# A change to a kernel

A Trainium2 kernel in Tile. Each change is traced through the code before it is run; then its result is given, and at the end why.

## The kernel

This version passes the check below.

~~~python
from contextlib import ExitStack
import numpy as np
import concourse.bass as bass
import concourse.tile as tile
from concourse import mybir
from concourse._compat import with_exitstack
F32 = mybir.dt.float32
BF16 = mybir.dt.bfloat16
I32 = mybir.dt.int32
AF = mybir.ActivationFunctionType
ALU = mybir.AluOpType
AX = mybir.AxisListType
PSUM = bass.MemoryType.PSUM
P = 128
S = 256
D = 256
G = 2
T = G * S
NT = T // P
CH, CD = 16, 16
FH, FD = 8, 64
INNER = FH * FD
HID = int(D * 4 * 2 / 3)
NJ = (HID + P - 1) // P
DEPTH = 2
WINDOW = 128
QK_SCALE = 8.0
BIG = 2.0**100
C_ID = 0
C_MASK = C_ID + P
C_IOTA = C_MASK + 3 * P
C_SEL = C_IOTA + S
C_ONE = C_SEL + 8
C_COLS = C_ONE + 2
def shape_constants():
    misc = np.zeros((P, C_COLS), np.float32)
    misc[:, C_ID : C_ID + P] = np.eye(P, dtype=np.float32)
    q, k = np.arange(P)[:, None], np.arange(P)[None, :]
    own = np.where(k > q, -BIG, 0.0)
    before = np.where(q > k, -BIG, 0.0)
    misc[:, C_MASK : C_MASK + 3 * P] = np.concatenate([own, before, own], 1)
    misc[:, C_IOTA : C_IOTA + S] = np.arange(S, dtype=np.float32)
    p = np.arange(P)
    misc[:, C_ONE] = np.where(p % 32 == CD, 1.0, 0.0)
    misc[:, C_ONE + 1] = np.where(p % 32 == CD + 1, 1.0, 0.0)
    for i in range(8):
        misc[CD * i : CD * i + CD, C_SEL + i] = 1.0
    half = np.arange(0, FD, 2, dtype=np.float32)
    inv = (1.0 / np.float32(10000.0) ** (half / np.float32(FD))).astype(np.float32)
    t = np.arange(S, dtype=np.float32)
    freqs = t[:, None] * inv[None, :]
    freqs = np.concatenate([freqs, freqs], 1)
    base = ((half + np.float32(0.4 * FD)) / np.float32(1.4 * FD)).astype(np.float32)
    power = (t - S // 2) / np.float32(WINDOW // 2)
    scale = base[None, :] ** power[:, None]
    scale = np.concatenate([scale, scale], 1)
    cos, sin = np.cos(freqs), np.sin(freqs)
    sin = np.concatenate([-sin[:, : FD // 2], sin[:, FD // 2 :]], 1)
    rope = np.stack(
        [cos * scale * QK_SCALE, sin * scale * QK_SCALE, cos / scale, sin / scale], 1
    )
    return misc, np.ascontiguousarray(rope.astype(np.float32))
@with_exitstack
def tile_kernel(ctx: ExitStack, tc: tile.TileContext, a: dict, out: bass.AP):
    nc = tc.nc
    x, f = a["x"], a["fside_BxSxS_0"]
    B = x.shape[0]
    NG = B // G
    const = ctx.enter_context(tc.tile_pool(name="const", bufs=1))
    w2k = ctx.enter_context(tc.tile_pool(name="w2k", bufs=12))
    w15 = ctx.enter_context(tc.tile_pool(name="w15", bufs=8))
    w4k = ctx.enter_context(tc.tile_pool(name="w4k", bufs=11))
    w8k = ctx.enter_context(tc.tile_pool(name="w8k", bufs=1))
    small = ctx.enter_context(tc.tile_pool(name="small", bufs=4))
    ps = ctx.enter_context(tc.tile_pool(name="ps", bufs=1, space=PSUM))
    banks = {"sc": 4, "mm": 3, "av": 1}
    ncol = iter(range(1 << 30))
    def sb2(shape):
        return w2k.tile(shape, F32, tag="t2", name=f"t2_{next(ncol)}")
    def sb15():
        return w15.tile([P, 3, P], F32, tag="e3", name=f"e3_{next(ncol)}")
    def sb4(shape):
        return w4k.tile(shape, F32, tag="t4", name=f"t4_{next(ncol)}")
    def sb8(shape):
        return w8k.tile(shape, F32, tag="t8", name=f"t8_{next(ncol)}")
    def sm(shape, tag, bufs=4):
        return small.tile(shape, F32, tag=tag, name=f"{tag}_{next(ncol)}", bufs=bufs)
    def bank(tag, shape=(P, 512)):
        return ps.tile(
            list(shape), F32, tag=tag, name=f"{tag}_{next(ncol)}", bufs=banks[tag]
        )
    turn = iter(range(1 << 30))
    def evacuate(dst, src):
        if next(turn) % 2:
            nc.vector.tensor_copy(dst, src)
        else:
            nc.scalar.copy(dst, src)
    def ld(dst, src):
        nc.sync.dma_start(out=dst, in_=src)
    def load_sequence(n):
        t = [sb2([P, 2, D]) for _ in range(2)]
        for dst, src in zip(t, (f, x)):
            ld(dst, src[n].rearrange("(t p) d -> p t d", p=P))
        return t
    misc = const.tile([P, C_COLS], F32, name="misc")
    ld(misc, a["c_misc"])
    loaded = {0: load_sequence(0)}
    ident = misc[:, C_ID : C_ID + P]
    mask = misc[:, C_MASK : C_MASK + 3 * P]
    sel = misc[:, C_SEL : C_SEL + 8]
    mean_w = const.tile([P, P], F32, name="mean_w")
    nc.vector.memset(mean_w, 1.0 / D)
    minus_half = const.tile([P, 2 * FH], F32, name="minus_half")
    nc.vector.memset(minus_half, -0.5)
    wq = const.tile([P, 2, D], F32, name="wq")
    ld(wq, a["L0_cond_Wq"].rearrange("(c p) e -> p c e", p=P))
    wk = const.tile([P, 2, D], F32, name="wk")
    ld(wk, a["L0_cond_Wk"].rearrange("(c p) e -> p c e", p=P))
    wv = const.tile([P, 2, D], F32, name="wv")
    ld(wv, a["L0_cond_Wv"].rearrange("(c p) e -> p c e", p=P))
    wo = const.tile([P, 2, D], F32, name="wo")
    ld(wo, a["L0_cond_Wo"].rearrange("(c p) e -> p c e", p=P))
    bv = const.tile([P, D], F32, name="bv")
    ld(bv, a["L0_cond_bv"].partition_broadcast(P))
    lens_i = const.tile([B, 1], I32, name="lens_i")
    ld(lens_i, a["itok_B_18_1004"].rearrange("(b c) -> b c", c=1))
    lens = const.tile([B, 1], F32, name="lens")
    nc.vector.tensor_copy(lens, lens_i)
    iota = sb2([B, S])
    ld(iota, a["c_misc"][0:B, C_IOTA : C_IOTA + S])
    behind = const.tile([B, S], F32, name="behind")
    nc.vector.tensor_scalar(behind, iota, lens, -BIG, ALU.is_ge, ALU.mult)
    with nc.allow_non_contiguous_dma(reason="vectors, once"):
        def column(src, name, cols):
            t = const.tile([P, cols], F32, name=name)
            ld(t, src.rearrange("(c p) -> p c", p=P))
            return t
        bo = column(a["L0_cond_bo"], "bo", 2)
        b_prev = column(a["L0_cond_b_prev"].rearrange("a b d -> (a b d)"), "b_prev", 2)
        b_self = column(a["L0_cond_b_self"].rearrange("a b d -> (a b d)"), "b_self", 2)
        bq = column(a["L0_cond_bq"], "bq", 2)
        bk = column(a["L0_cond_bk"], "bk", 2)
        lg, lb, b2, b1 = [], [], [], []
        full = HID // P
        for l in range(DEPTH):
            lg.append(column(a["L0_ffn_ln_g"][l], f"lg{l}", 2))
            lb.append(column(a["L0_ffn_ln_b"][l], f"lb{l}", 2))
            b2.append(column(a["L0_ffn_b2"][l], f"b2{l}", 2))
            t = const.tile([P, 2, NJ], F32, name=f"b1{l}")
            nc.vector.memset(t, 0.0)
            for i in range(2):
                v = a["L0_ffn_b1"][l, i * HID : (i + 1) * HID]
                ld(t[:, i, 0:full], v[0 : full * P].rearrange("(c p) -> p c", p=P))
                if HID > full * P:
                    ld(
                        t[0 : HID - full * P, i, full : full + 1],
                        v[full * P : HID].rearrange("(p c) -> p c", c=1),
                    )
            b1.append(t)
    pb = bank("mm")
    for n, (w, b) in enumerate(((wq, b_self), (wk, b_self), (wk, b_prev))):
        for j in range(2):
            for c in range(2):
                nc.tensor.matmul(
                    pb[:, 2 * n + j : 2 * n + j + 1],
                    lhsT=w[:, c, j * P : (j + 1) * P],
                    rhs=b[:, c : c + 1],
                    start=(c == 0),
                    stop=(c == 1),
                )
    bias_q = const.tile([P, 2], F32, name="bias_q")
    nc.vector.tensor_tensor(bias_q, pb[:, 0:2], bq, ALU.add)
    bias_ks = const.tile([P, 2], F32, name="bias_ks")
    nc.vector.tensor_tensor(bias_ks, pb[:, 2:4], bk, ALU.add)
    bias_kp = const.tile([P, 2], F32, name="bias_kp")
    nc.vector.tensor_tensor(bias_kp, pb[:, 4:6], bk, ALU.add)
    qh = const.tile([P, G, 4, S], F32, name="qh")
    kh = const.tile([P, G, 4, S], F32, name="kh")
    vh = const.tile([P, G, 2, CH, 32], F32, name="vh")
    for t, col in ((qh, 0), (kh, 1)):
        nc.gpsimd.tensor_copy(
            t.rearrange("p b g t -> p (b g t)"),
            misc[:, C_ONE + col : C_ONE + col + 1].to_broadcast([P, 4 * T]),
        )
    nc.gpsimd.memset(vh, 0.0)
    nc.gpsimd.memset(vh[:, :, :, :, CD : CD + 1], 1.0)
    rope0 = sb2([P, 2, 4, FD])
    ld(rope0, a["c_rope"].rearrange("(t p) j d -> p t j d", p=P))
    wqkv, wout, w1, w2, rope = [], [], [], [], []
    for l in range(DEPTH):
        t = const.tile([P, 2, 3 * INNER], F32, name=f"wqkv{l}")
        ld(t, a["L0_ffn_wqkv"][l].rearrange("(c p) e -> p c e", p=P))
        wqkv.append(t)
        t = const.tile([P, INNER // P, D], F32, name=f"wout{l}")
        ld(t, a["L0_ffn_wo"][l].rearrange("(c p) e -> p c e", p=P))
        wout.append(t)
        t = const.tile([P, 2, 2 * HID], F32, name=f"w1{l}")
        ld(t, a["L0_ffn_w1"][l].rearrange("(c p) e -> p c e", p=P))
        w1.append(t)
        t = const.tile([P, NJ, D], F32, name=f"w2{l}")
        ld(t[:, 0:full, :], a["L0_ffn_w2"][l, 0 : full * P].rearrange("(c p) e -> p c e", p=P))
        if HID > full * P:
            ld(t[0 : HID - full * P, full, :], a["L0_ffn_w2"][l, full * P : HID])
        w2.append(t)
        r = const.tile([P, 2, 4, FD], F32, name=f"rope{l + 1}")
        h = FD // 2
        for n, name in enumerate(("q_scale", "k_scale")):
            sc = small.tile([P, FD], F32, tag="qks", name=f"{name}{l}", bufs=2)
            ld(sc, a[f"L0_ffn_{name}"][l].partition_broadcast(P))
            for t in range(2):
                nc.vector.tensor_tensor(
                    r[:, t, 2 * n, :], rope0[:, t, 2 * n, :], sc, ALU.mult
                )
                for to, of in ((slice(0, h), slice(h, FD)), (slice(h, FD), slice(0, h))):
                    nc.vector.tensor_tensor(
                        r[:, t, 2 * n + 1, to], rope0[:, t, 2 * n + 1, to], sc[:, of], ALU.mult
                    )
        rope.append(r)
        pb = bank("mm", (P, 2, NJ))
        for i in range(2):
            for j in range(NJ):
                m = min(P, HID - j * P)
                e0 = i * HID + j * P
                for c in range(2):
                    nc.tensor.matmul(
                        pb[:m, i, j : j + 1],
                        lhsT=w1[l][:, c, e0 : e0 + m],
                        rhs=lb[l][:, c : c + 1],
                        start=(c == 0),
                        stop=(c == 1),
                    )
        for j0, j1 in ((0, full), (full, NJ)):
            m = min(P, HID - j0 * P)
            part = b1[l][:m, :, j0:j1]
            nc.vector.tensor_tensor(part, part, pb[:m, :, j0:j1], ALU.add)
    stream = [const.tile([P, 2, G, S + 1], F32, name=f"stream{i}") for i in range(2)]
    for t in stream:
        nc.vector.memset(t[:, :, :, 0:1], 0.0)
    THIN, DENSE = 0, 1
    def projected(w, j, src):
        pm = bank("mm", (P, S))
        for c in range(2):
            nc.tensor.matmul(
                pm,
                lhsT=w[:, c, j * P : (j + 1) * P],
                rhs=src[:, c, :],
                start=(c == 0),
                stop=(c == 1),
            )
        return pm
    def turned_tiles(src):
        dst = sb2([P, 2, S])
        pt = bank("sc", (P, 2, S))
        for c in range(2):
            for t in range(2):
                nc.tensor.transpose(
                    pt[:, c, t * P : (t + 1) * P], src[:, t, c * P : (c + 1) * P], ident
                )
        evacuate(dst, pt)
        return dst
    def prepared(p, b, kept):
        n = G * p + b
        ft, xt = loaded.pop(n)
        if n + 1 < B:
            loaded[n + 1] = load_sequence(n + 1)
        for i in range(4):
            r = 32 * i + CD
            ld(
                kh[r : r + 1, b, :, :],
                behind[n : n + 1, :].unsqueeze(1).to_broadcast([1, 4, S]),
            )
        yield THIN, 0.65
        fT = turned_tiles(ft)
        yield THIN, 0.65
        xT = turned_tiles(xt)
        qc, kc, prod = sb2([P, 2, S]), sb2([P, 2, S]), sb2([P, 2, S])
        def spread(dst, src):
            for m in range(8):
                r = 32 * (m % 4)
                ld(dst[r : r + CD, b, m // 4 :: 2, :], src[CD * m : CD * m + CD, :, :])
        for j in range(2):
            yield DENSE, 0.86
            pm = projected(wq, j, fT)
            nc.scalar.activation(qc[:, j, :], pm, AF.Identity, bias=bias_q[:, j : j + 1])
        spread(qh, qc)
        for j in range(2):
            yield DENSE, 0.86
            pm = projected(wk, j, xT)
            nc.scalar.activation(kc[:, j, :], pm, AF.Identity, bias=bias_kp[:, j : j + 1])
        spread(kh, kc)
        for j in range(2):
            yield DENSE, 0.86
            pm = projected(wk, j, fT)
            nc.vector.scalar_tensor_tensor(
                prod[:, j, :], pm, bias_ks[:, j : j + 1], qc[:, j, :], ALU.add, ALU.mult
            )
        vs = sb2([P, 2, D])
        for t in range(2):
            yield DENSE, 1.72
            pm = bank("mm")
            for i, src in enumerate((xT, fT)):
                for c in range(2):
                    nc.tensor.matmul(
                        pm[:, i * D : (i + 1) * D],
                        lhsT=src[:, c, t * P : (t + 1) * P],
                        rhs=wv[:, c, :],
                        start=(c == 0),
                        stop=(c == 1),
                    )
            nc.vector.tensor_tensor(
                vh[:, b, t, :, 0:CD],
                pm[:, 0:D].rearrange("p (h d) -> p h d", h=CH),
                bv.rearrange("p (h d) -> p h d", h=CH),
                ALU.add,
            )
            nc.vector.tensor_tensor(vs[:, t, :], pm[:, D : 2 * D], bv, ALU.add)
        yield THIN, 1.2
        pf = bank("mm", (P, 2, CH))
        for t in range(2):
            for j in range(2):
                nc.tensor.matmul(
                    pf[:, t, 8 * j : 8 * j + 8],
                    lhsT=prod[:, j, t * P : (t + 1) * P],
                    rhs=sel,
                    start=True,
                    stop=True,
                )
        nself = sm([P, 2, CH], "nself", 2)
        nc.vector.tensor_scalar(nself, pf, -0.25, None, ALU.mult)
        kept[b] = vs, nself
    def attended(p, b, kept, res):
        vs, nself = kept.pop(b)
        mx = sm([P, 2, CH], "mx", 2)
        for h0 in range(0, CH, 2):
            yield THIN, 0.45
            sc = [bank("sc", (P, 2, S)) for _ in range(2)]
            for t in range(2):
                for n in range(2):
                    g, r = (h0 + n) // 4, 32 * ((h0 + n) % 4)
                    nc.tensor.matmul(
                        sc[n][:, t, :],
                        lhsT=qh[r : r + CD + 1, b, g, t * P : (t + 1) * P],
                        rhs=kh[r : r + CD + 1, b, g, :],
                        start=True,
                        stop=True,
                    )
            for n in range(2):
                nc.vector.tensor_reduce(mx[:, :, h0 + n], sc[n], AX.X, ALU.max)
        nm = sm([P, 2, CH], "nm", 2)
        nc.vector.scalar_tensor_tensor(nm, mx, -0.25, nself, ALU.mult, ALU.min)
        es = sm([P, 2, CH], "es", 2)
        nc.gpsimd.tensor_tensor(es, nm, nself, ALU.subtract)
        nc.scalar.activation(es, es, AF.Exp)
        yield THIN, 0.4
        pt = bank("sc", (P, 2, P))
        for t in range(2):
            nc.tensor.transpose(pt[0:CH, t, :], nm[:, t, :], ident)
        rows = sm([CH, S], "rows", 1)
        nc.scalar.activation(
            rows, pt[0:CH].rearrange("h t q -> h (t q)"), AF.Copy, scale=4.0
        )
        for i in range(4):
            r = 32 * i + CD + 1
            ld(qh[r : r + 1, b, :, :], rows[i::4, :])
        oh = sb4([P, 4, S])
        def weights(g):
            eT = []
            for h0 in range(0, 4, 2):
                sc = [bank("sc", (P, 2, S)) for _ in range(2)]
                for k in range(2):
                    for n in range(2):
                        r = 32 * (h0 + n)
                        nc.tensor.matmul(
                            sc[n][:, k, :],
                            lhsT=kh[r : r + CD + 2, b, g, k * P : (k + 1) * P],
                            rhs=qh[r : r + CD + 2, b, g, :],
                            start=True,
                            stop=True,
                        )
                for n in range(2):
                    e = sb2([P, 2, S])
                    nc.scalar.activation(e, sc[n], AF.Exp, scale=0.25)
                    eT.append(e)
            return eT
        def weighed(g, eT):
            acc = bank("av", (P, S))
            for k in range(2):
                for i in range(4):
                    nc.tensor.matmul(
                        acc[32 * i : 32 * i + 32, :],
                        lhsT=vh[:, b, k, 4 * g + i, :],
                        rhs=eT[i][:, k, :],
                        start=(k == 0),
                        stop=(k == 1),
                    )
            evacuate(oh[:, g, :], acc)
        eT = {}
        for g in range(5):
            if g < 4:
                yield THIN, 0.9
                eT[g] = weights(g)
            if g:
                yield THIN, 0.9
                weighed(g - 1, eT.pop(g - 1))
        at = sb2([P, 2, D])
        for t in range(2):
            yield THIN, 0.65
            pt = bank("sc", (P, 4, P))
            for g in range(4):
                nc.tensor.transpose(pt[:, g, :], oh[:, g, t * P : (t + 1) * P], ident)
            o = pt.rearrange("p g (i r) -> p (g i) r", r=32)
            den = sm([P, CH], "den")
            nc.vector.tensor_tensor(den, o[:, :, CD], es[:, t, :], ALU.add)
            nc.vector.reciprocal(den, den)
            tv = sb2([P, CH, CD])
            nc.gpsimd.tensor_tensor(
                tv,
                vs[:, t, :].rearrange("p (h d) -> p h d", h=CH),
                es[:, t, :].unsqueeze(2).to_broadcast([P, CH, CD]),
                ALU.mult,
            )
            nc.vector.tensor_tensor(tv, tv, o[:, :, 0:CD], ALU.add)
            nc.gpsimd.tensor_tensor(
                at[:, t, :].rearrange("p (h d) -> p h d", h=CH),
                tv,
                den.unsqueeze(2).to_broadcast([P, CH, CD]),
                ALU.mult,
            )
        yield THIN, 0.65
        aT = turned_tiles(at)
        for e in range(2):
            yield DENSE, 0.86
            pm = projected(wo, e, aT)
            nc.scalar.activation(
                res[:, e, b, 1:], pm, AF.Identity, bias=bo[:, e : e + 1]
            )
    def attention(l, res):
        def shifted(c, t):
            b, w = divmod(t, 2)
            return res[:, c, b, 1 - c + w * P : 1 - c + (w + 1) * P]
        v, qT, kT, raws = {}, {}, {}, {}
        def projections(t):
            b, w = divmod(t, 2)
            if w == 0:
                v[b], qT[b], kT[b] = sb4([P, 2, FH, FD]), sb4([P, 4, S]), sb4([P, 4, S])
            raws[t] = raw = sb4([P, 2, FH, FD])
            ss = sm([P, 2, FH], "ss")
            for j in range(3):
                yield DENSE, 1.72
                pm = bank("mm", (P, FH, FD))
                for c in range(2):
                    nc.tensor.matmul(
                        pm,
                        lhsT=shifted(c, t),
                        rhs=wqkv[l][:, c, j * INNER : (j + 1) * INNER],
                        start=(c == 0),
                        stop=(c == 1),
                    )
                if j == 2:
                    nc.scalar.copy(v[b][:, w], pm)
                    continue
                sq = sb2([P, FH, FD])
                nc.scalar.activation(sq, pm, AF.Square)
                nc.vector.tensor_reduce(ss[:, j, :], sq, AX.X, ALU.add)
                h = FD // 2
                cos, sin = rope[l][:, w, 2 * j, :], rope[l][:, w, 2 * j + 1, :]
                nc.vector.tensor_tensor(
                    raw[:, j], pm, cos.unsqueeze(1).to_broadcast([P, FH, FD]), ALU.mult
                )
                rot = sb2([P, FH, FD])
                for to, of in ((slice(0, h), slice(h, FD)), (slice(h, FD), slice(0, h))):
                    nc.vector.tensor_tensor(
                        rot[:, :, to],
                        pm[:, :, of],
                        sin[:, to].unsqueeze(1).to_broadcast([P, FH, h]),
                        ALU.mult,
                    )
                nc.gpsimd.tensor_tensor(raw[:, j], raw[:, j], rot, ALU.add)
            nc.vector.tensor_scalar(ss, ss, 1e-24, None, ALU.max)
            nc.gpsimd.tensor_tensor(
                ss.rearrange("p j h -> p (j h)"),
                ss.rearrange("p j h -> p (j h)"),
                minus_half,
                ALU.pow,
            )
            for j in range(2):
                nc.gpsimd.tensor_tensor(
                    raw[:, j],
                    raw[:, j],
                    ss[:, j, :].unsqueeze(2).to_broadcast([P, FH, FD]),
                    ALU.mult,
                )
        def turns(t):
            b, w = divmod(t, 2)
            raw = raws.pop(t)
            for j, dst in ((0, qT[b]), (1, kT[b])):
                yield THIN, 0.65
                pt = bank("sc", (P, 4, P))
                flat = raw[:, j].rearrange("p h d -> p (h d)")
                for c in range(4):
                    nc.tensor.transpose(pt[:, c, :], flat[:, c * P : (c + 1) * P], ident)
                evacuate(dst[:, :, w * P : (w + 1) * P], pt)
        oT = sb8([P, 4, T])
        def scores(item):
            b, c = item
            sc = [bank("sc", (P, 3 * P)) for _ in range(2)]
            for w in range(2):
                for i in range(2):
                    r = FD * i
                    nc.tensor.matmul(
                        sc[i][:, w * P : (2 * w + 1) * P],
                        lhsT=qT[b][r : r + FD, c, w * P : (w + 1) * P],
                        rhs=kT[b][r : r + FD, c, 0 : (w + 1) * P],
                        start=True,
                        stop=True,
                    )
            nm = sm([P, 2, 2], "nmf")
            den = sm([P, 2, 2], "denf")
            es = []
            for i in range(2):
                e = sb15()
                for w in range(2):
                    flat = e[:, w : 2 * w + 1, :].rearrange("p k q -> p (k q)")
                    nc.vector.tensor_tensor_reduce(
                        out=flat,
                        in0=sc[i][:, w * P : (2 * w + 1) * P],
                        in1=mask[:, w * P : (2 * w + 1) * P],
                        scale=-1.0,
                        scalar=3.0e38,
                        op0=ALU.add,
                        op1=ALU.min,
                        accum_out=nm[:, i, w : w + 1],
                    )
                for w in range(2):
                    flat = e[:, w : 2 * w + 1, :].rearrange("p k q -> p (k q)")
                    nc.scalar.activation(
                        flat,
                        flat,
                        AF.Exp,
                        bias=nm[:, i, w : w + 1],
                        scale=-1.0,
                        accum_out=den[:, i, w : w + 1],
                    )
                es.append(e)
            nc.vector.reciprocal(den, den)
            for i in range(2):
                for w in range(2):
                    flat = es[i][:, w : 2 * w + 1, :].rearrange("p k q -> p (k q)")
                    nc.vector.tensor_scalar(flat, flat, den[:, i, w : w + 1], None, ALU.mult)
            return es
        def turned(es):
            eTs = []
            for e in es:
                pt = bank("sc", (P, 3, P))
                for k in range(3):
                    nc.tensor.transpose(pt[:, k, :], e[:, k, :], ident)
                eT = sb15()
                evacuate(eT, pt)
                eTs.append(eT)
            return eTs
        def weighed(item, eTs):
            b, c = item
            acc = bank("av", (P, S))
            for k, w, tile_, start in (
                (slice(0, 2), slice(0, S), 0, True),
                (slice(2, 3), slice(P, S), 1, False),
            ):
                for i in range(2):
                    r = FD * i
                    nc.tensor.matmul(
                        acc[r : r + FD, w],
                        lhsT=v[b][:, tile_, 2 * c + i, :],
                        rhs=eTs[i][:, k, :].rearrange("p k q -> p (k q)"),
                        start=start,
                        stop=not start,
                    )
            evacuate(oT[:, c, b * S : (b + 1) * S], acc)
        for t in range(3):
            yield from projections(t)
        yield from turns(0)
        yield from turns(1)
        yield from projections(3)
        items = [(b, c) for b in range(G) for c in range(4)]
        es, eTs = {}, {}
        for s in range(len(items) + 2):
            if s < len(items):
                if s == 4:
                    yield from turns(2)
                    yield from turns(3)
                yield THIN, 0.65
                es[s] = scores(items[s])
            if 0 <= s - 1 < len(items):
                yield THIN, 1.0
                eTs[s - 1] = turned(es.pop(s - 1))
            if 0 <= s - 2 < len(items):
                yield THIN, 0.65
                weighed(items[s - 2], eTs.pop(s - 2))
        for e in range(2):
            yield DENSE, 3.44
            pm = bank("mm", (P, G, S))
            for c in range(4):
                nc.tensor.matmul(
                    pm.rearrange("p b s -> p (b s)"),
                    lhsT=wout[l][:, c, e * P : (e + 1) * P],
                    rhs=oT[:, c, :],
                    start=(c == 0),
                    stop=(c == 3),
                )
            nc.vector.tensor_tensor(res[:, e, :, 1:], res[:, e, :, 1:], pm, ALU.add)
    def feedforward(l, res):
        shifted = [res[:, c, :, 1 - c : 1 - c + S] for c in range(2)]
        yield DENSE, 1.72
        pm = bank("mm", (P, G, S))
        for c in range(2):
            nc.tensor.matmul(pm, lhsT=mean_w, rhs=shifted[c], start=(c == 0), stop=(c == 1))
        cen, sq = sb4([P, 2, T]), sb4([P, 2, T])
        for c in range(2):
            nc.vector.tensor_tensor(
                cen[:, c, :].rearrange("p (b s) -> p b s", b=G), shifted[c], pm, ALU.subtract
            )
            nc.scalar.activation(sq[:, c], cen[:, c], AF.Square)
        yield THIN, 2.3
        pv = bank("mm", (P, NT))
        for t in range(NT):
            for c in range(2):
                nc.tensor.matmul(
                    pv[:, t : t + 1],
                    lhsT=sq[:, c, t * P : (t + 1) * P],
                    rhs=mean_w[:, 0:1],
                    start=(c == 0),
                    stop=(c == 1),
                )
        rstd = sm([P, NT], "rstd", 2)
        nc.vector.tensor_scalar(rstd, pv, 1e-5, None, ALU.add)
        nc.gpsimd.tensor_tensor(rstd, rstd, minus_half[:, 0:NT], ALU.pow)
        yield THIN, 0.65
        pr = bank("mm")
        for t in range(NT):
            nc.tensor.transpose(
                pr[:, t * P : (t + 1) * P], rstd[:, t : t + 1].to_broadcast([P, P]), ident
            )
        hl = sb4([P, 2, T])
        for c in range(2):
            nc.vector.scalar_tensor_tensor(
                hl[:, c, :], cen[:, c, :], lg[l][:, c : c + 1], pr, ALU.mult, ALU.mult
            )
        def half(i, j):
            m = min(P, HID - j * P)
            pm = bank("mm")
            for c in range(2):
                e0 = i * HID + j * P
                nc.tensor.matmul(
                    pm[:m, :],
                    lhsT=w1[l][:, c, e0 : e0 + m],
                    rhs=hl[:, c, :],
                    start=(c == 0),
                    stop=(c == 1),
                )
            return m, pm
        run = NJ // 2
        for j0 in range(0, NJ, run):
            acts = []
            for j in range(j0, j0 + run):
                yield DENSE, 1.72
                m, pm = half(1, j)
                act = sb2([P, T])
                nc.scalar.activation(
                    act[:m, :], pm[:m, :], AF.Gelu, bias=b1[l][:m, 1, j : j + 1]
                )
                acts.append(act)
            for j in range(j0, j0 + run):
                yield DENSE, 1.72
                m, pm = half(0, j)
                act = acts[j - j0]
                nc.vector.scalar_tensor_tensor(
                    act[:m, :], pm[:m, :], b1[l][:m, 0, j : j + 1], act[:m, :], ALU.add, ALU.mult
                )
            for e in range(2):
                yield DENSE, 2.58
                y = bank("mm", (P, G, S))
                for j in range(j0, j0 + run):
                    m = min(P, HID - j * P)
                    nc.tensor.matmul(
                        y.rearrange("p b s -> p (b s)"),
                        lhsT=w2[l][:m, j, e * P : (e + 1) * P],
                        rhs=acts[j - j0][:m, :],
                        start=(j == j0),
                        stop=(j == j0 + run - 1),
                    )
                part = res[:, e, :, 1:]
                if j0:
                    nc.vector.tensor_tensor(part, part, y, ALU.add)
                else:
                    nc.vector.scalar_tensor_tensor(
                        part, y, b2[l][:, e : e + 1], part, ALU.add, ALU.add
                    )
    def finish(p, res):
        for b in range(G):
            n = G * p + b
            ot = sb2([P, 2, D])
            ld(ot, x[n].rearrange("(t p) d -> p t d", p=P))
            yield THIN, 0.65
            pt = bank("sc", (P, 2, D))
            for w in range(2):
                for c in range(2):
                    nc.tensor.transpose(
                        pt[:, w, c * P : (c + 1) * P],
                        res[:, c, b, 1 + w * P : 1 + (w + 1) * P],
                        ident,
                    )
            nc.vector.tensor_tensor(ot, ot, pt, ALU.add)
            nc.scalar.dma_start(out=out[n].rearrange("(t p) d -> p t d", p=P), in_=ot)
    def group(p):
        res = stream[p % 2]
        kept = {}
        for b in range(G):
            yield from prepared(p, b, kept)
        for b in range(G):
            yield from attended(p, b, kept, res)
        for l in range(DEPTH):
            yield from attention(l, res)
            yield from feedforward(l, res)
        yield from finish(p, res)
    HALF, SLACK, SHARE, MEMORY = 108.0, 8.0, 0.5, 3.0
    active = []
    started, filled = 0, SHARE
    while started < NG or active:
        if started < NG and len(active) < 2 and (not active or active[0][2] >= HALF * started):
            gen = group(started)
            active.append([gen, next(gen), HALF * started])
            started += 1
        pick = min(active, key=lambda g: g[2])
        if len(active) == 2:
            other = active[1 - active.index(pick)]
            want = DENSE if filled < SHARE else THIN
            if other[2] - pick[2] < SLACK and pick[1][0] != want and other[1][0] == want:
                pick = other
        kind, cost = pick[1]
        keep = MEMORY / (MEMORY + cost)
        filled = keep * filled + (1 - keep) * kind
        pick[2] += cost
        pick[1] = next(pick[0], None)
        if pick[1] is None:
            active.remove(pick)
_INS = [
    "x", "fside_BxSxS_0", "itok_B_18_1004",
    "L0_cond_Wq", "L0_cond_bq", "L0_cond_Wk", "L0_cond_bk", "L0_cond_Wv", "L0_cond_bv",
    "L0_cond_Wo", "L0_cond_bo", "L0_cond_b_prev", "L0_cond_b_self",
    "L0_ffn_wqkv", "L0_ffn_q_scale", "L0_ffn_k_scale", "L0_ffn_wo", "L0_ffn_ln_g", "L0_ffn_ln_b",
    "L0_ffn_w1", "L0_ffn_b1", "L0_ffn_w2", "L0_ffn_b2",
]
def kernel(**inputs):
    import concourse.bacc as _bacc
    from concourse.bass_utils import run_bass_kernel_spmd as _run
    nc = _bacc.Bacc("TRN2", target_bir_lowering=False, num_devices=1)
    given = {name: np.ascontiguousarray(inputs[name]) for name in _INS}
    given["c_misc"], given["c_rope"] = shape_constants()
    arrays, args = {}, {}
    for name, v in given.items():
        arrays[f"in_{name}_dram"] = v
        args[name] = nc.dram_tensor(
            f"in_{name}_dram", v.shape, mybir.dt.from_np(v.dtype), kind="ExternalInput"
        ).ap()
    out = nc.dram_tensor("out_0_dram", given["x"].shape, F32, kind="ExternalOutput").ap()
    with tile.TileContext(nc) as tc:
        tile_kernel(tc, args, out)
    r = _run(nc, [arrays], core_ids=[0])
    return r.results[0]["out_0_dram"]
~~~

## The check

Each version is built for the chip and then run in the instruction-level simulator with its race detector on. The run must end, and the outputs must be finite and agree with the reference within bounds. A version can fail by a data race, a semaphore race, a deadlock, NaN or inf, wrong values, a read of memory that it has not written, or a refusal by the build. The simulator fills memory that was never written with NaN and refuses most reads of bytes that still belong to an earlier tile. Tile gives a tile its slot at its first write; tiles of one tag take their slots in the order in which the code first writes them, while other ready work may be reordered; a deadlock over slots is found when the kernel is built.

## Change 1, to the kernel above

~~~diff
--- before.py
+++ after.py
@@ -69,8 +69,7 @@
     const = ctx.enter_context(tc.tile_pool(name="const", bufs=1))
     w2k = ctx.enter_context(tc.tile_pool(name="w2k", bufs=12))
     w15 = ctx.enter_context(tc.tile_pool(name="w15", bufs=8))
-    w4k = ctx.enter_context(tc.tile_pool(name="w4k", bufs=11))
-    w8k = ctx.enter_context(tc.tile_pool(name="w8k", bufs=1))
+    w4k = ctx.enter_context(tc.tile_pool(name="w4k", bufs=13))
     small = ctx.enter_context(tc.tile_pool(name="small", bufs=4))
     ps = ctx.enter_context(tc.tile_pool(name="ps", bufs=1, space=PSUM))
     banks = {"sc": 4, "mm": 3, "av": 1}
@@ -81,8 +80,6 @@
         return w15.tile([P, 3, P], F32, tag="e3", name=f"e3_{next(ncol)}")
     def sb4(shape):
         return w4k.tile(shape, F32, tag="t4", name=f"t4_{next(ncol)}")
-    def sb8(shape):
-        return w8k.tile(shape, F32, tag="t8", name=f"t8_{next(ncol)}")
     def sm(shape, tag, bufs=4):
         return small.tile(shape, F32, tag=tag, name=f"{tag}_{next(ncol)}", bufs=bufs)
     def bank(tag, shape=(P, 512)):
@@ -104,7 +101,7 @@
         return t
     misc = const.tile([P, C_COLS], F32, name="misc")
     ld(misc, a["c_misc"])
-    loaded = {0: load_sequence(0)}
+    loaded = {n: load_sequence(n) for n in range(G)}
     ident = misc[:, C_ID : C_ID + P]
     mask = misc[:, C_MASK : C_MASK + 3 * P]
     sel = misc[:, C_SEL : C_SEL + 8]
@@ -261,17 +258,15 @@
     def prepared(p, b, kept):
         n = G * p + b
         ft, xt = loaded.pop(n)
-        if n + 1 < B:
-            loaded[n + 1] = load_sequence(n + 1)
         for i in range(4):
             r = 32 * i + CD
             ld(
                 kh[r : r + 1, b, :, :],
                 behind[n : n + 1, :].unsqueeze(1).to_broadcast([1, 4, S]),
             )
-        yield THIN, 0.65
+        yield THIN, 0.5, 0.0
         fT = turned_tiles(ft)
-        yield THIN, 0.65
+        yield THIN, 0.5, 0.0
         xT = turned_tiles(xt)
         qc, kc, prod = sb2([P, 2, S]), sb2([P, 2, S]), sb2([P, 2, S])
         def spread(dst, src):
@@ -279,24 +274,24 @@
                 r = 32 * (m % 4)
                 ld(dst[r : r + CD, b, m // 4 :: 2, :], src[CD * m : CD * m + CD, :, :])
         for j in range(2):
-            yield DENSE, 0.86
+            yield DENSE, 0.86, 0.0
             pm = projected(wq, j, fT)
             nc.scalar.activation(qc[:, j, :], pm, AF.Identity, bias=bias_q[:, j : j + 1])
         spread(qh, qc)
         for j in range(2):
-            yield DENSE, 0.86
+            yield DENSE, 0.86, 0.0
             pm = projected(wk, j, xT)
             nc.scalar.activation(kc[:, j, :], pm, AF.Identity, bias=bias_kp[:, j : j + 1])
         spread(kh, kc)
         for j in range(2):
-            yield DENSE, 0.86
+            yield DENSE, 0.86, 0.0
             pm = projected(wk, j, fT)
             nc.vector.scalar_tensor_tensor(
                 prod[:, j, :], pm, bias_ks[:, j : j + 1], qc[:, j, :], ALU.add, ALU.mult
             )
         vs = sb2([P, 2, D])
         for t in range(2):
-            yield DENSE, 1.72
+            yield DENSE, 1.72, 0.0
             pm = bank("mm")
             for i, src in enumerate((xT, fT)):
                 for c in range(2):
@@ -314,7 +309,7 @@
                 ALU.add,
             )
             nc.vector.tensor_tensor(vs[:, t, :], pm[:, D : 2 * D], bv, ALU.add)
-        yield THIN, 1.2
+        yield THIN, 0.8, 0.0
         pf = bank("mm", (P, 2, CH))
         for t in range(2):
             for j in range(2):
@@ -328,30 +323,30 @@
         nself = sm([P, 2, CH], "nself", 2)
         nc.vector.tensor_scalar(nself, pf, -0.25, None, ALU.mult)
         kept[b] = vs, nself
-    def attended(p, b, kept, res):
-        vs, nself = kept.pop(b)
+    def largest(b, kept):
+        vs, nself = kept[b]
         mx = sm([P, 2, CH], "mx", 2)
-        for h0 in range(0, CH, 2):
-            yield THIN, 0.45
-            sc = [bank("sc", (P, 2, S)) for _ in range(2)]
+        for g in range(4):
+            yield THIN, 1.1, 0.5
+            sc = [bank("sc", (P, 2, S)) for _ in range(4)]
             for t in range(2):
-                for n in range(2):
-                    g, r = (h0 + n) // 4, 32 * ((h0 + n) % 4)
-                    nc.tensor.matmul(
-                        sc[n][:, t, :],
+                for i in range(4):
+                    r = 32 * i
+                    nc.tensor.matmul(
+                        sc[i][:, t, :],
                         lhsT=qh[r : r + CD + 1, b, g, t * P : (t + 1) * P],
                         rhs=kh[r : r + CD + 1, b, g, :],
                         start=True,
                         stop=True,
                     )
-            for n in range(2):
-                nc.vector.tensor_reduce(mx[:, :, h0 + n], sc[n], AX.X, ALU.max)
+            for i in range(4):
+                nc.vector.tensor_reduce(mx[:, :, 4 * g + i], sc[i], AX.X, ALU.max)
         nm = sm([P, 2, CH], "nm", 2)
         nc.vector.scalar_tensor_tensor(nm, mx, -0.25, nself, ALU.mult, ALU.min)
         es = sm([P, 2, CH], "es", 2)
         nc.gpsimd.tensor_tensor(es, nm, nself, ALU.subtract)
         nc.scalar.activation(es, es, AF.Exp)
-        yield THIN, 0.4
+        yield THIN, 0.4, 3.0
         pt = bank("sc", (P, 2, P))
         for t in range(2):
             nc.tensor.transpose(pt[0:CH, t, :], nm[:, t, :], ident)
@@ -362,25 +357,26 @@
         for i in range(4):
             r = 32 * i + CD + 1
             ld(qh[r : r + 1, b, :, :], rows[i::4, :])
+        kept[b] = vs, es
+    def attended(b, kept):
         oh = sb4([P, 4, S])
         def weights(g):
+            sc = [bank("sc", (P, 2, S)) for _ in range(4)]
+            for k in range(2):
+                for i in range(4):
+                    r = 32 * i
+                    nc.tensor.matmul(
+                        sc[i][:, k, :],
+                        lhsT=kh[r : r + CD + 2, b, g, k * P : (k + 1) * P],
+                        rhs=qh[r : r + CD + 2, b, g, :],
+                        start=True,
+                        stop=True,
+                    )
             eT = []
-            for h0 in range(0, 4, 2):
-                sc = [bank("sc", (P, 2, S)) for _ in range(2)]
-                for k in range(2):
-                    for n in range(2):
-                        r = 32 * (h0 + n)
-                        nc.tensor.matmul(
-                            sc[n][:, k, :],
-                            lhsT=kh[r : r + CD + 2, b, g, k * P : (k + 1) * P],
-                            rhs=qh[r : r + CD + 2, b, g, :],
-                            start=True,
-                            stop=True,
-                        )
-                for n in range(2):
-                    e = sb2([P, 2, S])
-                    nc.scalar.activation(e, sc[n], AF.Exp, scale=0.25)
-                    eT.append(e)
+            for i in range(4):
+                e = sb2([P, 2, S])
+                nc.scalar.activation(e, sc[i], AF.Exp, scale=0.25)
+                eT.append(e)
             return eT
         def weighed(g, eT):
             acc = bank("av", (P, S))
@@ -397,14 +393,15 @@
         eT = {}
         for g in range(5):
             if g < 4:
-                yield THIN, 0.9
+                yield THIN, 1.1, 0.5
                 eT[g] = weights(g)
             if g:
-                yield THIN, 0.9
+                yield THIN, 1.1, 0.5 if g < 4 else 2.5
                 weighed(g - 1, eT.pop(g - 1))
-        at = sb2([P, 2, D])
+        vs, es = kept[b]
+        kept[b] = at = sb2([P, 2, D])
         for t in range(2):
-            yield THIN, 0.65
+            yield THIN, 0.5, 1.0
             pt = bank("sc", (P, 4, P))
             for g in range(4):
                 nc.tensor.transpose(pt[:, g, :], oh[:, g, t * P : (t + 1) * P], ident)
@@ -426,15 +423,16 @@
                 den.unsqueeze(2).to_broadcast([P, CH, CD]),
                 ALU.mult,
             )
-        yield THIN, 0.65
-        aT = turned_tiles(at)
+    def conditioned(b, kept, res):
+        yield THIN, 0.5, 5.0
+        aT = turned_tiles(kept.pop(b))
         for e in range(2):
-            yield DENSE, 0.86
+            yield DENSE, 0.86, 0.0 if e else 1.5
             pm = projected(wo, e, aT)
             nc.scalar.activation(
                 res[:, e, b, 1:], pm, AF.Identity, bias=bo[:, e : e + 1]
             )
-    def attention(l, res):
+    def attention(l, res, ahead):
         def shifted(c, t):
             b, w = divmod(t, 2)
             return res[:, c, b, 1 - c + w * P : 1 - c + (w + 1) * P]
@@ -446,7 +444,7 @@
             raws[t] = raw = sb4([P, 2, FH, FD])
             ss = sm([P, 2, FH], "ss")
             for j in range(3):
-                yield DENSE, 1.72
+                yield DENSE, 1.72, 0.5
                 pm = bank("mm", (P, FH, FD))
                 for c in range(2):
                     nc.tensor.matmul(
@@ -494,13 +492,13 @@
             b, w = divmod(t, 2)
             raw = raws.pop(t)
             for j, dst in ((0, qT[b]), (1, kT[b])):
-                yield THIN, 0.65
+                yield THIN, 0.5, 1.0
                 pt = bank("sc", (P, 4, P))
                 flat = raw[:, j].rearrange("p h d -> p (h d)")
                 for c in range(4):
                     nc.tensor.transpose(pt[:, c, :], flat[:, c * P : (c + 1) * P], ident)
                 evacuate(dst[:, :, w * P : (w + 1) * P], pt)
-        oT = sb8([P, 4, T])
+        oT = {}
         def scores(item):
             b, c = item
             sc = [bank("sc", (P, 3 * P)) for _ in range(2)]
@@ -574,8 +572,22 @@
                         start=start,
                         stop=not start,
                     )
-            evacuate(oT[:, c, b * S : (b + 1) * S], acc)
-        for t in range(3):
+            evacuate(oT[b][:, c, :], acc)
+        def summed(b):
+            pm = bank("mm", (P, 2, S))
+            for e in range(2):
+                for c in range(4):
+                    nc.tensor.matmul(
+                        pm[:, e, :],
+                        lhsT=wout[l][:, c, e * P : (e + 1) * P],
+                        rhs=oT[b][:, c, :],
+                        start=(c == 0),
+                        stop=(c == 3),
+                    )
+            nc.vector.tensor_tensor(res[:, :, b, 1:], res[:, :, b, 1:], pm, ALU.add)
+        yield from projections(0)
+        yield from ahead
+        for t in range(1, 3):
             yield from projections(t)
         yield from turns(0)
         yield from turns(1)
@@ -584,32 +596,26 @@
         es, eTs = {}, {}
         for s in range(len(items) + 2):
             if s < len(items):
+                b, c = items[s]
+                if c == 0:
+                    oT[b] = sb4([P, 4, S])
                 if s == 4:
                     yield from turns(2)
                     yield from turns(3)
-                yield THIN, 0.65
+                yield THIN, 0.8, 0.5
                 es[s] = scores(items[s])
             if 0 <= s - 1 < len(items):
-                yield THIN, 1.0
+                yield THIN, 0.75, 0.5 if s < len(items) else 3.0
                 eTs[s - 1] = turned(es.pop(s - 1))
             if 0 <= s - 2 < len(items):
-                yield THIN, 0.65
+                yield THIN, 0.8, 0.3 if s <= len(items) else 1.2
                 weighed(items[s - 2], eTs.pop(s - 2))
-        for e in range(2):
-            yield DENSE, 3.44
-            pm = bank("mm", (P, G, S))
-            for c in range(4):
-                nc.tensor.matmul(
-                    pm.rearrange("p b s -> p (b s)"),
-                    lhsT=wout[l][:, c, e * P : (e + 1) * P],
-                    rhs=oT[:, c, :],
-                    start=(c == 0),
-                    stop=(c == 3),
-                )
-            nc.vector.tensor_tensor(res[:, e, :, 1:], res[:, e, :, 1:], pm, ALU.add)
+            if s in (6, len(items) + 1):
+                yield DENSE, 3.44, 0.3 if s == 6 else 1.0
+                summed(0 if s == 6 else 1)
     def feedforward(l, res):
         shifted = [res[:, c, :, 1 - c : 1 - c + S] for c in range(2)]
-        yield DENSE, 1.72
+        yield DENSE, 1.72, 1.5
         pm = bank("mm", (P, G, S))
         for c in range(2):
             nc.tensor.matmul(pm, lhsT=mean_w, rhs=shifted[c], start=(c == 0), stop=(c == 1))
@@ -619,7 +625,7 @@
                 cen[:, c, :].rearrange("p (b s) -> p b s", b=G), shifted[c], pm, ALU.subtract
             )
             nc.scalar.activation(sq[:, c], cen[:, c], AF.Square)
-        yield THIN, 2.3
+        yield THIN, 2.0, 3.5
         pv = bank("mm", (P, NT))
         for t in range(NT):
             for c in range(2):
@@ -633,7 +639,7 @@
         rstd = sm([P, NT], "rstd", 2)
         nc.vector.tensor_scalar(rstd, pv, 1e-5, None, ALU.add)
         nc.gpsimd.tensor_tensor(rstd, rstd, minus_half[:, 0:NT], ALU.pow)
-        yield THIN, 0.65
+        yield THIN, 0.5, 3.5
         pr = bank("mm")
         for t in range(NT):
             nc.tensor.transpose(
@@ -661,7 +667,7 @@
         for j0 in range(0, NJ, run):
             acts = []
             for j in range(j0, j0 + run):
-                yield DENSE, 1.72
+                yield DENSE, 1.72, 0.0 if j else 2.5
                 m, pm = half(1, j)
                 act = sb2([P, T])
                 nc.scalar.activation(
@@ -669,14 +675,14 @@
                 )
                 acts.append(act)
             for j in range(j0, j0 + run):
-                yield DENSE, 1.72
+                yield DENSE, 1.72, 0.0
                 m, pm = half(0, j)
                 act = acts[j - j0]
                 nc.vector.scalar_tensor_tensor(
                     act[:m, :], pm[:m, :], b1[l][:m, 0, j : j + 1], act[:m, :], ALU.add, ALU.mult
                 )
             for e in range(2):
-                yield DENSE, 2.58
+                yield DENSE, 2.58, 0.0 if e else 1.5
                 y = bank("mm", (P, G, S))
                 for j in range(j0, j0 + run):
                     m = min(P, HID - j * P)
@@ -699,7 +705,7 @@
             n = G * p + b
             ot = sb2([P, 2, D])
             ld(ot, x[n].rearrange("(t p) d -> p t d", p=P))
-            yield THIN, 0.65
+            yield THIN, 0.5, 1.0
             pt = bank("sc", (P, 2, D))
             for w in range(2):
                 for c in range(2):
@@ -710,38 +716,69 @@
                     )
             nc.vector.tensor_tensor(ot, ot, pt, ALU.add)
             nc.scalar.dma_start(out=out[n].rearrange("(t p) d -> p t d", p=P), in_=ot)
-    def group(p):
+    kept = [{} for _ in range(NG)]
+    def prepare(p):
+        for b in range(G):
+            yield from prepared(p, b, kept[p])
+    def front(p):
         res = stream[p % 2]
-        kept = {}
         for b in range(G):
-            yield from prepared(p, b, kept)
+            yield from largest(b, kept[p])
         for b in range(G):
-            yield from attended(p, b, kept, res)
-        for l in range(DEPTH):
-            yield from attention(l, res)
-            yield from feedforward(l, res)
+            yield from attended(b, kept[p])
+            if b == 0:
+                first = conditioned(0, kept[p], res)
+        yield from first
+        yield from attention(0, res, conditioned(1, kept[p], res))
+    def back(p):
+        res = stream[p % 2]
+        yield from feedforward(0, res)
+        yield from attention(1, res, ())
+        for n in range(G * (p + 2), min(G * (p + 3), B)):
+            loaded[n] = load_sequence(n)
+        yield from feedforward(1, res)
         yield from finish(p, res)
-    HALF, SLACK, SHARE, MEMORY = 108.0, 8.0, 0.5, 3.0
-    active = []
-    started, filled = 0, SHARE
-    while started < NG or active:
-        if started < NG and len(active) < 2 and (not active or active[0][2] >= HALF * started):
-            gen = group(started)
-            active.append([gen, next(gen), HALF * started])
-            started += 1
-        pick = min(active, key=lambda g: g[2])
-        if len(active) == 2:
-            other = active[1 - active.index(pick)]
-            want = DENSE if filled < SHARE else THIN
-            if other[2] - pick[2] < SLACK and pick[1][0] != want and other[1][0] == want:
-                pick = other
-        kind, cost = pick[1]
-        keep = MEMORY / (MEMORY + cost)
-        filled = keep * filled + (1 - keep) * kind
-        pick[2] += cost
-        pick[1] = next(pick[0], None)
-        if pick[1] is None:
-            active.remove(pick)
+        if p + 2 < NG:
+            yield from prepare(p + 2)
+    FRONT, BACK, LEAD, SHARE, MEMORY = 85.0, 142.0, 0.08, 0.5, 3.0
+    state = {"now": 0.0, "filled": SHARE}
+    def woven(*lanes):
+        active = []
+        for gen, time in lanes:
+            unit = next(gen, None)
+            if unit:
+                active.append({"gen": gen, "time": time, "used": 0.0, "unit": unit, "free": state["now"] + unit[2]})
+        while active:
+            now = state["now"]
+            ready = [g for g in active if g["free"] <= now] or [min(active, key=lambda g: g["free"])]
+            pick = min(ready, key=lambda g: g["used"] / g["time"])
+            want = DENSE if state["filled"] < SHARE else THIN
+            for other in ready:
+                ahead = other["used"] / other["time"] - pick["used"] / pick["time"]
+                if pick["unit"][0] != want and other["unit"][0] == want and ahead < LEAD:
+                    pick = other
+            kind, cost, _ = pick["unit"]
+            keep = MEMORY / (MEMORY + cost)
+            state["filled"] = keep * state["filled"] + (1 - keep) * kind
+            state["now"] = max(now, pick["free"]) + cost
+            pick["used"] += cost
+            pick["unit"] = next(pick["gen"], None)
+            if pick["unit"] is None:
+                active.remove(pick)
+            else:
+                pick["free"] = state["now"] + pick["unit"][2]
+    woven((prepare(0), 1.0))
+    for n in range(G, min(2 * G, B)):
+        loaded[n] = load_sequence(n)
+    for p in range(NG + 1):
+        lanes = []
+        if p < NG:
+            lanes.append((front(p), FRONT))
+        if p:
+            lanes.append((back(p - 1), BACK))
+        elif NG > 1:
+            lanes.append((prepare(1), FRONT / 4))
+        woven(*lanes)
 _INS = [
     "x", "fside_BxSxS_0", "itok_B_18_1004",
     "L0_cond_Wq", "L0_cond_bq", "L0_cond_Wk", "L0_cond_bk", "L0_cond_Wv", "L0_cond_bv",
~~~

### Trace

1. The diff in order:
   - Pools: `w4k` goes from 11 to 13 slots, and `w8k` goes.
   - `loaded` starts with both sequences of group 0, and `prepared` no longer loads ahead.
   - Yields become triples (kind, cost, delay).
   - `largest` is split out of `attended` and takes four "sc" banks per g. `weights` does the same.
   - `conditioned` is split off and takes `at` from `kept`.
   - `attention` takes `ahead`. `oT` becomes two t4 tiles, and `summed(b)` replaces the tail.
   - `group` becomes `prepare`, `front` and `back`, and `woven` replaces the scheduler loop. `qh`, `kh` and `vh` are untouched.

2. Space. A t4 tile is 4 KiB per partition, so 11 × 4 + 8 = 52 KiB before and 13 × 4 = 52 KiB after. PSUM still has 4 + 3 + 1 = 8 banks. Nothing grows.

3. Do four "sc" banks in one unit break anything? In `largest`, `sc[i][:, t, :]` fills 256 columns per t, 512 in all, which is one bank. The four heads start at partitions 0, 32, 64 and 96, each with its own bank. Four tiles fit four slots, and the readers (`tensor_reduce` or `AF.Exp`) take no "sc" slot. This closes.

4. Does `summed` mix accumulation groups? One bank holds columns 0-255 for e=0 and 256-511 for e=1. The e=0 chain runs c=0..3 to its stop before e=1 starts. The Trainium skill's PSUM page says that a first matmul clears written-bits, not data, so the finished half stays. At s=6 `weighed` has done items 0 to 4, so `oT[0]` is complete with c=0..3. At s=9 item 7 is done, and so is `oT[1]`. All projections have read `res` by then. Sound.

5. `ahead`: `projections(0)` reads `res` of b=0, written by `first`. `conditioned(1)` then writes b=1, and t=2, the first reader of b=1, comes after. `kept[b]` passes (vs, nself), then (vs, es), then `at`, and each is set before its reader. `yield from ()` is legal. Closed.

6. t2 slots, 12. In round 0 the tiles that depend on later t2 writes are two `vs`, two loaded tiles of sequence 3, `fT`, `xT` and `qc`, which is 7. Four `e` tiles make 11. `weighed` for them needs only "av" and t4, so it can run while the next `e` waits for a slot. Such a wait resolves.

7. t4 slots, 13. With first writes in order, one attention holds at its widest v0, v1, qT0, kT0, two raws, `oT[0]`, qT1 and kT1, which is 9. Back's attention spans roughly used 35 to 85 of 142, and front's starts near 0.4 of its 85. When front is filling, back's early tiles are mostly finishable without new t4 slots. No cycle is seen, though this is not an exhaustive count.

8. Who owns `qh`, `kh` and `vh` when lanes overlap? They have shape `[P, G, 4, S]` and the like, indexed only by b, so groups p and p+1 share the same bytes. `prepared(p, b)` writes them; `largest` and `attended` of the same p read them. Thus prepare(p+1) must be written after attended(p, b). For accesses to the same bytes Tile honours the order in which the code is written, so a write placed earlier in the program feeds every later read of those bytes until the next write.

9. Middle rounds. `back(p-1)` calls `prepare(p+1)` last. Before it come feedforward (about 35), attention (about 50), feedforward (about 35) and `finish`, so it begins near 0.85 of `BACK`. Front's attended units end at 2 × (4 × 1.1 + 0.4) + 2 × (8 × 1.1 + 1.0) = 29.2 of 85, about 0.34. The reads precede the writes there.

10. Round 0. The lanes are `(front(0), FRONT)` and, under `elif NG > 1`, `(prepare(1), FRONT / 4)`, time 21.25. Setup of `woven` calls `next(gen)` on each. `front(0)` stops at the first yield of `largest`, before any matmul. `prepare(1)` then runs to its first yield: n = 2, and `ld(kh[r : r + 1, b, :, :], behind[n : n + 1, :]...)` with b=0 overwrites sequence 0's mask rows with sequence 2's. Every matmul of `largest(0)` is written after that.

11. Could the weave still save the projected values? prepare(1) reaches `spread(qh, qc)` for b=0 after 0.5 + 0.5 + 0.86 + 0.86 = 2.72 used, ratio 0.128. Front at that ratio has used about 10.9. `largest` for both b ends at 9.6, and `attended(0)` covers 9.6 to 19.4, with `attended(1)` after it. `spread(kh, kc)` follows at 4.44, ratio 0.21, front about 17.8. Front's delays of 0.5 and 3.0 leave it not ready at times, and the zero-delay prepare lane then takes the turn, so the overwrites come earlier still. `LEAD` of 0.08 cannot move all of them past front's 29.2 at 0.34.

12. So the later `weights(g)` of group 0 use sequence 2's queries and keys for b=0, while row CD+1 still carries the maxima of sequence 0. `vh[:, 0]` is replaced too, at 6.16 used or later, ratio about 0.29, by which time `attended(1)` is running. For b=1 the mask row is overwritten near used 10.4, after much of its attention.

13. Does anything conditional avoid this? It needs NG > 1. B is not printed. The two `stream` buffers and the old two-group loop suggest B above 2. With B = 2 the lane would not exist.

14. Nature of the damage. Tile orders each write against the accesses written before it, so this is no race. All bytes have been written, so nothing is read unwritten. The exponent is a mismatched score minus an old maximum, divided by 4, which is moderate for ordinary inputs; masked keys give 0. The denominator also holds the positive `es`. Results should be finite.

15. Forecast. Slot pressure on t2 and t4 is a possible fault without a cycle shown. The overwrite of `kh`, `qh` and `vh` of group 0 by `prepare(1)` in round 0 is fixed by program order on every schedule once NG > 1. Finite wrong values in group 0's conditioned attention are expected, and they flow through both layers to the output.

Verdict before the run: it gives wrong values (chance of passing: 7 in 100).

### Result

The version produced NaN or inf.

~~~text
NonfiniteError: dt.float32@sc_122_750_set:[[512, 128], [1, 512]]_acted has 45 nonfinite elements, 0.06866455078125%
~~~

## Trying a fix

Step 12 found this fault: `prepare(1)` replaces queries and keys while old maxima remain. The 45 nonfinite values are 45/65536 of a 128-by-512 "sc" tile, the shape `weights` passes to `AF.Exp`. Step 14's forecast of moderate exponents is wrong. A repair must write `prepare(1)` after both `attended`.

~~~diff
--- before.py
+++ after.py
@@ -727,7 +727,7 @@
         for b in range(G):
             yield from attended(b, kept[p])
-            if b == 0:
-                first = conditioned(0, kept[p], res)
-        yield from first
+    def joined(p):
+        res = stream[p % 2]
+        yield from conditioned(0, kept[p], res)
         yield from attention(0, res, conditioned(1, kept[p], res))
     def back(p):
@@ -774,5 +774,10 @@
         lanes = []
         if p < NG:
-            lanes.append((front(p), FRONT))
+            if p:
+                lane = (unit for part in (front(p), joined(p)) for unit in part)
+            else:
+                woven((front(p), 1.0))
+                lane = joined(p)
+            lanes.append((lane, FRONT))
         if p:
             lanes.append((back(p - 1), BACK))
~~~

Round 0 now writes every read of `qh`, `kh` and `vh` by group 0 before `prepare(1)` begins, which still overlaps `joined(0)`. Later rounds keep their order. No space is added. The new risk is t2: four loaded tiles and two `vs` stay live during `weights`, leaving six slots for `e`; `weighed` can free them without another t2 tile. A hidden slot cycle or a misordered middle round would still fail the run. Chance of passing: 85 in 100.

The patched version passed the check.

The run confirms that ordering group 0's reads first suffices; the patched version was not run on a chip. The patch cures the fault and gives up round 0's overlap of `prepare(1)` with `largest` and `attended`. "must write `prepare(1)` after both `attended`" is too strong: `prepared(1, 0, ...)` needs only `attended(0, ...)`, and separate buffers would also do. "Later rounds keep their order" is not assured: `state` carries over.

## Why change 1 failed

The rule comes from the code: `kh`, `qh` and `vh` are indexed only by `b`, and a row maximum bounds the exponent only for the same queries, keys and mask. The old loop held the next group back until `active[0][2] >= HALF * started`, after both `attended` calls.

A chip would be harmed: the wrong operands are fixed by program order, and an overflow is no checker artefact.

The trace in hindsight. Steps 10 to 12 found the overwrite; step 14 went wrong: "a mismatched score minus an old maximum, divided by 4, which is moderate for ordinary inputs". Nothing bounded it. `nm` protects the `Exp` only while scores and maximum share operands, and step 12 had just shown they did not. Step 15's "Finite wrong values" rests on step 14 and falls with it.

Step 11 paced the lanes by ratio, putting `spread(qh, qc)` near front 10.9. Running `woven`, with `filled` near 0.76 after `prepare(0)`, gives picks prepare, front, prepare, prepare, front, prepare. At the last pick the 0.5 delay leaves front not ready, so the spread comes at front 2.2. Step 12's "row CD+1 still carries the maxima of sequence 0" is therefore not right: `largest(0)` reads sequence 2's mask throughout and sequence 2's queries for g=2 and g=3. Step 12's "by which time `attended(1)` is running" is also false: the first write to `vh` follows the 1.72 cost, at 7.88, and front is then at 4.4. Nominal pace at 10.4 would put front at 41.6, past 29.2; the picks put it at 5.9, after one `largest` unit of b=1, so the claim that much of its attention was done is false.

The patched version keeps the slot counts of the pools and has no deadlock, though it removes the overlap of `prepare(1)` with `attended` that step 6 counted.

To carry over. When a change lets a preparation lane run beside the consumer of an earlier group on buffers that the groups share, check that each overwrite is written after the last read of the old contents; step the scheduler through its picks, delays included. If a subtracted maximum can go stale, allow for an overflow in `Exp` as well as wrong values.
